# A change to a kernel

A Trainium2 kernel in raw Bass. Each change is traced through the code before it is run; then its result is given, and at the end why.

## The inputs

From the reference program:

~~~python
kernel_name = 'mk_decoder_preln_d1_seqx_r4_f1fa40'
~~~

The reference program's inputs, by name, type and shape:

~~~text
x: float32 [8, 256, 512]
ctx_2048: float32 [8, 256, 512]
mask_Bx1x2048_fk1: float32 [8, 1, 512]
L0_attn_W_qkv: float32 [8192, 512]
L0_attn_W_z: float32 [4096, 512]
L0_attn_W_b: float32 [32, 512]
L0_attn_W_a: float32 [32, 512]
L0_attn_conv_w: float32 [8192, 1, 4]
L0_attn_dt_bias: float32 [32]
L0_attn_A_log: float32 [32]
L0_attn_norm_w: float32 [128]
L0_attn_W_out: float32 [512, 4096]
L0_xattn_Wq: float32 [256, 256]
L0_xattn_bq: float32 [256]
L0_xattn_Wk: float32 [256, 256]
L0_xattn_bk: float32 [256]
L0_xattn_Wv: float32 [256, 256]
L0_xattn_bv: float32 [256]
L0_ffn_W1: float32 [2048, 512]
L0_ffn_W2: float32 [512, 2048]
L0_ffn_W3: float32 [2048, 512]
~~~

## The kernel

This version passes the check below. Parts that the changes do not touch are left out, as marked.

~~~python
from contextlib import ExitStack
import numpy as np
import concourse.bass as bass
from concourse import mybir
F32 = mybir.dt.float32
F32R = mybir.dt.float32r
F16 = mybir.dt.float16
ALU = mybir.AluOpType
ACT = mybir.ActivationFunctionType
AX_X = mybir.AxisListType.X
P = 128
BATCH, SEQ, HID = 8, 256, 512
TILES = BATCH * SEQ // P
TOK = BATCH * SEQ
KT = HID // P
HK, PV, TAPS = 16, 2, 4
NV = HK * PV
CHUNKS = 2 + 2 * PV
WIN = 512
NSEC = TOK // WIN
PIECES = CHUNKS + PV
# ... lines 22 to 29 left out
HC = HID // (2 * BATCH)
# ... lines 31 to 37 left out
class Event:
    def __init__(self, sem, per_round):
        self.sem, self.n = sem, per_round
    def wait(self, eng, rnd, idx):
        if isinstance(rnd, Section):
            eng.wait_ge(self.sem, rnd.head * (NSEC * self.n) + (rnd.k * self.n + idx + 1))
        else:
            eng.wait_ge(self.sem, rnd * self.n + (idx + 1))
    def wait_before(self, eng, rnd):
# ... lines 47 to 49 left out
        elif not isinstance(rnd, int) or rnd > 0:
# ... lines 51 to 62 left out
def layernorm_transposed(nc, tag, x_all, cols, xh, xl, prefetch=None):
    with ExitStack() as ctx:
# ... lines 65 to 80 left out
        if prefetch is not None:
# ... lines 82 to 85 left out
        def _(dve):
# ... lines 87 to 102 left out
            def lower_parts(r):
                for u in range(4):
                    i = r * 4 + u
                    dve.wait_ge(hi_done, i + 1)
                    dve.tensor_tensor(xl[:, :, bass.ds(i * P, P)],
                                      bank[u][:, :].rearrange("p (k t) -> p k t", k=KT),
                                      xh[:, :, bass.ds(i * P, P)].bitcast(F32), ALU.subtract).then_inc(lo_done, 1)
# ... lines 110 to 115 left out
        def _(act):
# ... lines 117 to 121 left out
            for i in range(TILES):
                act.wait_ge(turned, i + 1)
                act.activation(xh[:, :, bass.ds(i * P, P)],
                               bank[i % 4][:, :].rearrange("p (k t) -> p k t", k=KT), ACT.Copy).then_inc(hi_done, 1)
        @block.tensor
        def _(pe):
            def four(r):
                for u in range(4):
# ... lines 130 to 133 left out
                    for k in range(KT):
# ... lines 135 to 139 left out
def gates(nc, xh, xl, wab_d, gate_const, cols, beta, decay_rows):
    with ExitStack() as ctx:
        m = Memory(nc, ctx)
        w = m.sb("wab", [P, KT, 2 * NV])
        wh = m.sb("wab_hi", [P, KT, 2 * NV], F32R)
        wl = m.sb("wab_lo", [P, KT, 2 * NV], F32R)
# ... lines 146 to 168 left out
        def _(pe):
            pe.wait_ge(split, 2)
            for w in range(NSEC):
# ... lines 172 to 174 left out
                for k in range(KT):
                    for a, b in ((wh, xh), (wl, xh), (wh, xl)):
                        mm = pe.matmul(wide[w % 2][0:2 * NV, :], a[:, k, :], b[:, k, w * WIN:(w + 1) * WIN],
                                       start=(n == 0), stop=(n == 3 * KT - 1))
                        n += 1
                mm.then_inc(product, 1)
            for i in range(TILES):
                pe.wait_ge(taken, i * P // WIN + 1)
# ... lines 183 to 186 left out
            for i in range(TILES):
                j = i * P // WIN
                pe.transpose((wide + bank)[j][0:NV, (i * P) % WIN:(i * P) % WIN + P], decay[:, i, :], cols["ident"])\
# ... lines 190 to 214 left out
        def _(act):
            act.preload_act_table_set(LOG_EXP)
            for w in range(NSEC):
                act.wait_ge(product, w + 1)
                act.activation(gt[:, w * WIN:(w + 1) * WIN], wide[w % 2][0:2 * NV, :], ACT.Copy).then_inc(taken, 1)
# ... lines 220 to 229 left out
            act.activation(sp[:, :, :], sp[:, :, :], ACT.Ln, bias=cols["one"]).then_inc(astep, 1)
            for w in range(NSEC):
                act.wait_ge(rows_turned, (w + 1) * WIN // P)
                act.activation(gt[0:NV, w * WIN:(w + 1) * WIN], (wide + bank)[w][0:NV, :], ACT.Exp).then_inc(rows_done, 1)
def delta_net(nc, y_all, xh, xl, w_d, conv_w, cols, lmask, half_mask, beta, decay_rows):
    with ExitStack() as ctx:
        m = Memory(nc, ctx)
        NM = 2 * PV
        WIDE = 5
        WC = KT * P
        KEY, QUERY, VALUE, GATE = 0, 1, 2, 2 + PV
        w_raw = m.sb("w_raw", [P, RING, WC])
        w_hi = m.sb("w_hi", [P, CHUNKS, WC], F32R)
        w_lo = m.sb("w_lo", [P, CHUNKS, WC], F32R)
        wo_hi = m.sb("wo_hi", [P, PV, HID], F32R)
        wo_lo = m.sb("wo_lo", [P, PV, HID], F32R)
        cin = [m.sb(f"conv_in{i}", [P, 2, SEQ + TAPS - 1]) for i in range(2)]
        cv = [m.sb(f"conv_{n}", [P, WIN]) for n in ("k", "q", "v0", "v1")]
        ez = [m.sb(f"exp_z{p}", [P, WIN]) for p in range(PV)]
        sz = [m.sb(f"silu_z{p}", [P, WIN]) for p in range(PV)]
        ksq = m.sb("square", [P, WIN])
        krn = m.sb("rnorm", [P, WIN])
        kn = m.sb("k_normed", [P, WIN])
        v_t = m.sb("v_tok", [P, 2, NM * P])
        v_r = m.sb("rhs_rounded", [P, NM * P], F32R)
        tu0 = m.sb("t_and_u0", [P, 2 * NM * P], F16)
        beta_diag = m.sb("beta_diag", [P, NM, TRI + 2])
        dec = m.sb("decays", [P, NM, TRI + 2])
        a_t = m.sb("a_t", [P, NM, TRI])
        b_t = m.sb("b_t", [P, NM, TRI])
        a_n = m.sb("i_minus_a", [P, 2, NM * P], F16)
        ez16 = [e[:, :].bitcast(F16) for e in ez]
        W = NM * P
        H = W // 2
        pair = [tu0[:, :], ez16[1][:, 0:2 * W]]
        t_i, u_i = [x[:, 0:W] for x in pair], [x[:, W:2 * W] for x in pair]
        x_l = [[m.sb(f"x_l{c}_{lv}", [P, W], F16) for lv in range(1, LEVELS)] for c in range(2)]
        u_f = m.sb("u_final", [P, 2, NM * P], F32R)
        d0 = m.sb("delta_first", [P, NM * P], F32R)
        res = m.sb("residual", [P, NM * P], F32R)
        beta_s = m.sb("beta_section", [P, 4, PV])
        conv_t = m.sb("conv_w_section", [P, GATE * TAPS])
        delta = [v_t[:, c, :] for c in range(2)]
        g_hi, g_lo = [u_f[:, p, :] for p in range(PV)], [d0, res]
        osq = [ksq, kn]
        gat = [krn, ksq]
        pj = [m.ps(f"pj{i}") for i in range(2)]
        xp = [m.ps(f"xp{i}") for i in range(2)]
        tp, up = m.ps("tp"), m.ps("up")
        ms = [m.ps(f"ms{i}") for i in range(2)]
        tu_bank = (tp, ms[1])
        kq_bank, sum_bank = (ms[0], ms[1], up, ms[0]), (tp, ms[1])
        E = {}
        for name, n in dict(
                pj=4, cin=4, c3=4, cv=12, pz=2, ez=2, zc=2, e1=2, lz=2, rz=2, sz=2,
                beta_s=1, bd=8, conv_t=1,
                ksq=1, kssp=1, kss=1, kln=1, krn=1, kn=1, kq=4, dec=4,
                vt=2, vc=2, vr=1, at=4, bt=4, an=2, u0=2, t0=2,
                xp=2 * LEVELS - 2, xm=2 * (WIDE - 1), xa=6, tu=2 * LEVELS - 2, tc=2 * LEVELS - 2, uc=2,
                d0p=2, d0=2, rd0=2, rp=2, res=2, dp2=2, delta=2, cp=1, rhs1=1, rhs1r=1,
                op=2, osq=2, oss=2, oln=2, ors=2, g1=2, g2=2, ghi=2, glo=2, y=4, yadd=4).items():
            E[name] = m.event("e_" + name, n)
        w_loaded = [m.event(f"w_loaded{i}", 16 * PIECES // RING) for i in range(RING)]
        w_rounded, w_split = m.event("w_rounded", PIECES), m.event("w_split", PIECES)
        pads, ones_set = m.sem("pads"), m.sem("ones_set")
        rows_in = m.event("decay_rows_in", 32)
        ident, ident16, ones = cols["ident"], cols["ident16"], cols["ones"]
        block = ctx.enter_context(nc.Block())
        def by_mat(ap):
            return ap.rearrange("p (m t) -> p m t", m=NM)
        def mat(q):
            return slice(q * P, (q + 1) * P)
        def slot(q):
            return q % PV * 2 + q // PV
        def half(q):
            return slice(q * (P // 2), (q + 1) * (P // 2))
        def runs(ap, lv, odd=0):
            b = 1 << lv
            return ap.rearrange("p (n r) -> p n r", r=2 * b)[:, :, odd * b:(odd + 1) * b]
        def half_pair(c, lv):
# ... lines 310 to 317 stand in the diff
                    if j >= 2:
                        E["c3"].wait(pe, t, j - 2)
                elif j < VALUE:
                    E["vc"].wait(pe, s, j)
                elif j < GATE:
# ... lines 323 to 335 stand in the diff
            E["bt"].wait_before(pe, t)
            pe.matmul(ms[0][:, :], ones, ksq[:, :], start=True, stop=True).then_inc(E["kssp"].sem, 1)
        def pe_kq(pe, t, i):
            if i == 0:
                E["kn"].wait(pe, t, 0)
            if i == 2:
                E["cv"].wait(pe, t, QUERY * 3 + 2)
            if i == 3:
                E["at"].wait(pe, t, 1)
            bank, right, o = kq_bank[i], (kn, cv[QUERY])[i // 2], (i % 2) * SEQ
            pe.matmul(bank[:, 0:SEQ], kn[:, o:o + P], right[:, o:o + SEQ], start=True, stop=False,
                      skip_group_check=True)
            pe.matmul(bank[:, SEQ:TRI], kn[:, o + P:o + SEQ], right[:, o + P:o + SEQ], start=False, stop=True,
                      skip_group_check=True).then_inc(E["kq"].sem, 1)
        def pe_values(pe, s, c):
            if c == 0:
                E["cv"].wait(pe, s, (VALUE + PV - 1) * 3 + 2)
            E["zc"].wait_before(pe, s)
            for q in range(NM):
                o = (q // PV) * SEQ + c * P
                mm = pe.transpose(pj[c][:, mat(q)], cv[VALUE + q % PV][:, o:o + P], ident)
            mm.then_inc(E["vt"].sem, 1)
        def pe_out_norms(pe, s, p, more):
            E["osq"].wait(pe, s, p)
# ... lines 360 to 381 stand in the diff
                E["oln"].wait(pe, s + -1, c)
            for q in range(NM):
                mm = pe.matmul(tu_bank[c][:, mat(q)], u_i[c][:, mat(q)], ident16, start=(q == 0),
                               stop=(q == NM - 1), skip_group_check=True)
            mm.then_inc(E["t0"].sem, 1)
        def pe_x(pe, s, lv, c, after_out):
            E["tc"].wait(pe, s, 2 * (lv - 1) + c)
            if lv == 1 and after_out:
                E["g1"].wait(pe, s + -1, c)
            for q in range(NM):
                mm = pe.matmul(xp[c][:, half(q)], a_n[:, c, mat(q)], runs(t_i[c][:, mat(q)], lv),
                               start=(q == 0), stop=(q == NM - 1), skip_group_check=True)
            mm.then_inc(E["xp"].sem, 1)
        def pe_tu(pe, s, lv, c):
            if lv < WIDE:
                E["xm"].wait(pe, s, 2 * (lv - 1) + c)
            else:
                E["xa"].wait(pe, s, 2 * c + 1 if lv == WIDE else 4 + c)
            x = x_l[c][lv - 1]
            if lv < LEVELS - 1:
                for q in range(NM):
                    pe.matmul(tu_bank[c][:, half(q)], u_i[c][:, mat(q)], runs(x[:, mat(q)], lv), start=(q == 0),
                              stop=False, skip_group_check=True)
                for q in range(NM):
                    mm = pe.matmul(tu_bank[c][:, half(NM + q)], x[:, mat(q)], runs(u_i[c][:, mat(q)], lv, 1),
                                   start=False, stop=(q == NM - 1), skip_group_check=True)
            else:
                for q in range(NM):
                    mm = pe.matmul(tu_bank[c][:, mat(q)], x[:, mat(q)], u_i[c][:, mat(q)], start=(q == 0),
                                   stop=(q == NM - 1), skip_group_check=True)
            mm.then_inc(E["tu"].sem, 1)
        def pe_group(pe, bank, left, right, event):
            for q in range(NM):
                mm = pe.matmul(bank[:, mat(q)], left(q), right[:, mat(q)], start=(q == 0), stop=(q == NM - 1),
# ... lines 416 to 426 stand in the diff
                pe_out_norms(pe, s + -1, 0, True)
                pe_out_norms(pe, s + -1, 1, True)
            proj(KEY, 0)
# ... lines 430 to 450 stand in the diff
            if nxt:
                pe_norms(pe, s + 1)
            E["d0"].wait(pe, s, 0)
            pe_group(pe, xp[1], lambda q: a_t[:, q, 0:P], d0[:, :].bitcast(F32), "rp")
            proj(GATE, 0)
            E["res"].wait(pe, s, 0)
            pe_group(pe, tp, lambda q: u_f[:, 0, mat(q)], res, "dp2")
            proj(GATE, 1)
            E["delta"].wait(pe, s, 0)
            pe_group(pe, up, lambda q: a_t[:, q, P:SEQ], delta[0], "cp")
            E["uc"].wait(pe, s, 1)
            if nxt:
                pe_kq(pe, s + 1, 0)
                pe_kq(pe, s + 1, 1)
            E["rhs1r"].wait(pe, s, 0)
            pe_group(pe, xp[0], lambda q: u_f[:, 1, mat(q)], v_r, "d0p")
            proj(GATE + 1, 0)
            E["d0"].wait(pe, s, 1)
            pe_group(pe, xp[1], lambda q: a_t[:, q, SEQ:TRI], d0[:, :].bitcast(F32), "rp")
            proj(GATE + 1, 1)
            E["res"].wait(pe, s, 1)
            pe_group(pe, tp, lambda q: u_f[:, 1, mat(q)], res, "dp2")
            if nxt:
                pe_kq(pe, s + 1, 2)
                pe_kq(pe, s + 1, 3)
            E["delta"].wait(pe, s, 1)
            E["bt"].wait(pe, s, 3)
            for p in range(PV):
                for bl in range(2):
                    q = bl * PV + p
                    o = bl * SEQ
                    pe.matmul(xp[p][:, o:o + SEQ], delta[0][:, mat(q)], b_t[:, q, 0:SEQ],
                              start=(bl == 0), stop=False, skip_group_check=True)
                    mm = pe.matmul(xp[p][:, o + P:o + SEQ], delta[1][:, mat(q)],
                                   b_t[:, q, SEQ:TRI], start=False, stop=True, skip_group_check=True)
                mm.then_inc(E["op"].sem, 1)
# ... lines 487 to 494 stand in the diff
                pe_kq(pe, first, i)
        def pe_epilogue(pe, s, hk):
            for p in range(PV):
                pe_out_norms(pe, s, p, False)
            for i in range(4):
                pe_y(pe, s, hk, i, ("zc", s, 0))
        def act_conv(act, t, j):
            E["pj"].wait(act, t, j)
            if j < 2:
                E["cv"].wait_before(act, t)
            else:
                E["cv"].wait(act, t, (j - 2) * 3 + 2)
            (E["kq"], E["kq"], E["vt"], E["vt"])[j].wait_before(act, t)
            E["conv_t"].wait(act, t, 0)
            act.activation(cin[j % 2][:, :, TAPS - 1:],
                           pj[j % 2][:, :].rearrange("p (b t) -> p b t", b=2), ACT.Copy)\
               .then_inc(E["cin"].sem, 1)
            act.activation(cv[j][:, :], pj[j % 2][:, :], ACT.Copy,
                           scale=conv_t[:, j * TAPS + TAPS - 1:(j + 1) * TAPS])\
               .then_inc(E["c3"].sem, 1)
        def act_gate(act, s, p):
            E["pz"].wait(act, s, p)
            E["sz"].wait_before(act, s)
            act.activation(ez[p][:, :], pj[p][:, :], ACT.Exp, scale=-1.0).then_inc(E["ez"].sem, 1)
            E["g2"].wait_before(act, s)
            act.activation(sz[p][:, :], pj[p][:, :], ACT.Copy).then_inc(E["zc"].sem, 1)
        def act_sigmoid(act, s, p):
            E["e1"].wait(act, s, p)
            act.activation(ez[p][:, :], ez[p][:, :], ACT.Ln).then_inc(E["lz"].sem, 1)
            E["lz"].wait(act, s, p)
            act.activation(ez[p][:, :], ez[p][:, :], ACT.Exp, scale=-1.0).then_inc(E["rz"].sem, 1)
        def act_square(act, t, s):
            E["cv"].wait(act, t, KEY * 3 + 2)
            if s is not None:
                E["glo"].wait_before(act, s)
            act.activation(ksq[:, :], cv[KEY][:, :], ACT.Square).then_inc(E["ksq"].sem, 1)
        def act_norms(act, t):
            E["kss"].wait(act, t, 0)
            act.activation(krn[:, :], krn[:, :], ACT.Ln, scale=SS_SCALE).then_inc(E["kln"].sem, 1)
            E["kln"].wait(act, t, 0)
            act.activation(krn[:, :], krn[:, :], ACT.Exp, scale=-0.5, bias=cols["half_ln_scale"])\
               .then_inc(E["krn"].sem, 1)
        def act_out_norms(act, s, p):
            E["oss"].wait(act, s, p)
            act.activation(gat[p][:, :], sum_bank[p][:, :], ACT.Ln, scale=1.0 / P, bias=cols["rms_eps"])\
               .then_inc(E["oln"].sem, 1)
            E["oln"].wait(act, s, p)
            act.activation(gat[p][:, :], gat[p][:, :], ACT.Exp, scale=-0.5).then_inc(E["ors"].sem, 1)
        def act_out_squares(act, s):
            for p in range(PV):
                E["op"].wait(act, s, p)
                act.activation(osq[p][:, :], xp[p][:, :], ACT.Square).then_inc(E["osq"].sem, 1)
        def act_round_gated(act, s, p):
            E["g2"].wait(act, s, p)
            act.activation(g_hi[p][:, :], gat[p][:, :], ACT.Copy).then_inc(E["ghi"].sem, 1)
        def act_section(act, s, bp, hk, prev, nxt, first, more):
            if prev:
                act_out_squares(act, s + -1)
            for c in range(2):
                E["vt"].wait(act, s, c)
                act.activation(v_t[:, c, :], pj[c][:, :], ACT.Copy).then_inc(E["vc"].sem, 1)
            for p in range(PV):
                if prev:
                    act_out_norms(act, s + -1, p)
            for c in range(2):
                E["t0"].wait(act, s, c)
                if c == 1:
                    E["sz"].wait_before(act, s)
                act.activation(t_i[c], tu_bank[c][:, :], ACT.Copy).then_inc(E["tc"].sem, 1)
            if nxt:
                act_conv(act, s + 1, KEY)
            for lv in range(1, LEVELS):
                if lv >= WIDE:
                    for c in range(2):
                        act_x(act, s, lv, c)
                for c in range(2):
                    E["tu"].wait(act, s, 2 * (lv - 1) + c)
                    if lv < LEVELS - 1:
                        act.activation(half_pair(c, lv),
                                       tu_bank[c][:, :].rearrange("p (a n i) -> p a n i", a=2, i=1 << lv), ACT.Copy)\
# ... lines 575 to 577 left out
                if lv in (1, 2, 3) and nxt:
                    act_conv(act, s + 1, QUERY + lv - 1)
                if lv == 1 and prev:
                    for p in range(PV):
                        act_round_gated(act, s + -1, p)
                if lv == 4:
                    E["vc"].wait(act, s, 0)
                    act.activation(v_r[:, :], v_t[:, 0, :], ACT.Copy).then_inc(E["vr"].sem, 1)
                    if bp == 2 and more:
                        for j in (VALUE, VALUE + 1):
                            E["pj"].wait(act, s + 1, j)
                            act_weights(act, hk + 1, j)
                    if bp == 0 and not first:
                        for j in (GATE, GATE + 1):
                            E["pz"].wait(act, s + -1, j - GATE)
                            act_weights(act, hk, j)
                if lv == 3 and bp == 2 and more:
                    for j in (KEY, QUERY):
                        E["pj"].wait(act, s + 1, j)
                        act_weights(act, hk + 1, j)
                if lv == 1 and bp == 1 and not first:
# ... lines 599 to 601 left out
                if lv == 5 and nxt:
# ... lines 603 to 605 left out
            if nxt:
# ... lines 607 to 610 left out
            if nxt:
# ... lines 612 to 615 left out
            if nxt:
# ... lines 617 to 620 left out
        def piece(j):
            return (w_hi[:, j, :], w_lo[:, j, :]) if j < CHUNKS else (wo_hi[:, j - CHUNKS, :], wo_lo[:, j - CHUNKS, :])
        def act_weights(act, hk_w, j):
            w_loaded[j % RING].wait(act, hk_w, 16 * (j // RING) + 15)
            act.activation(piece(j)[0], w_raw[:, j % RING, :], ACT.Copy).then_inc(w_rounded.sem, 1)
        def dve_weights(dve, hk_w, j):
            w_rounded.wait(dve, hk_w, j)
            hi, lo = piece(j)
            dve.tensor_tensor(lo, w_raw[:, j % RING, :], hi.bitcast(F32), ALU.subtract).then_inc(w_split.sem, 1)
# ... lines 630 to 637 left out
        def act_beta(act, t, q):
# ... lines 639 to 641 left out
            for c in range(2):
                o = c * (SEQ + 1) + 1
                act.activation(beta_diag[:, slot(q), o:o + P], ident, ACT.Copy,
                               scale=beta_s[:, 2 * (q // PV) + c, q % PV:q % PV + 1]).then_inc(E["bd"].sem, 1)
        def act_prologue(act):
            first = Section(0, 0)
            act.wait_ge(pads, 5)
            for q in range(NM):
                act_beta(act, first, q)
            for j in range(RING):
                act_weights(act, 0, j)
            for j in range(GATE):
                act_conv(act, first, j)
            for j in range(RING, PIECES):
                act_weights(act, 0, j)
            act_square(act, first, None)
            act_norms(act, first)
        def act_epilogue(act, s, hk):
            act_out_squares(act, s)
            for p in range(PV):
                act_out_norms(act, s, p)
            for p in range(PV):
                act_round_gated(act, s, p)
        def dve_beta(dve, s, bp, hk):
            E["bd"].wait_before(dve, s)
            dve.tensor_scalar(beta_s[:, :, :], beta[:, 4 * bp:4 * bp + 4, bass.ds(hk * PV, PV)], 1.0, None, ALU.mult)\
               .then_inc(E["beta_s"].sem, 1)
        def dve_conv_weights(dve, t, hk):
            E["cv"].wait_before(dve, t)
            E["c3"].wait_before(dve, t)
            dve.tensor_scalar(conv_t[:, :], conv_w[:, bass.ds(hk * (GATE * TAPS), GATE * TAPS)], 1.0, None, ALU.mult)\
               .then_inc(E["conv_t"].sem, 1)
        def dve_conv(dve, t, j, between=()):
            for tap in (2, 1, 0):
                if tap == 2:
                    E["conv_t"].wait(dve, t, 0)
                    E["cin"].wait(dve, t, j)
                    E["c3"].wait(dve, t, j)
# ... lines 680 to 702 left out
        def dve_table(dve, t, b, c, out, kq, done, after):
            E["kq"].wait(dve, t, kq)
            E["dec"].wait(dve, t, b * PV + PV - 1)
            sl = (slice(0, SEQ), slice(SEQ, TRI))[c]
            o = c + after
            dve.tensor_tensor(out[:, b * PV:(b + 1) * PV, sl], dec[:, b:NM:2, sl.start + o:sl.stop + o],
                              kq_bank[kq][:, sl].unsqueeze(1).to_broadcast([P, PV, sl.stop - sl.start]), ALU.mult)\
# ... lines 710 to 712 left out
        def dve_b(dve, s, prev):
            if prev:
                E["op"].wait(dve, s + -1, PV - 1)
# ... lines 716 to 718 left out
        def dve_gated_rest(dve, s, p):
            E["ghi"].wait(dve, s, p)
            dve.tensor_tensor(g_lo[p][:, :], gat[p][:, :], g_hi[p][:, :].bitcast(F32), ALU.subtract)\
# ... lines 722 to 735 left out
        def dve_gated(dve, s):
            for p in range(PV):
# ... lines 738 to 740 left out
            for p in range(PV):
# ... lines 742 to 744 left out
        def dve_y(dve, s, bp, i):
            E["y"].wait(dve, s, i)
            E["yadd"].wait_before(dve, s)
            dve.tensor_tensor(y_all[:, 4 * bp + i, :], y_all[:, 4 * bp + i, :], pj[i % 2][:, :],
                              ALU.add).then_inc(E["yadd"].sem, 1)
# ... lines 750 to 759 left out
        def dve_section(dve, s, bp, hk, prev, nxt, first, more):
            t, nhk, nbp = s + 1, (nxt or (0, 0))[0], (nxt or (0, 0))[1]
            dve_inverse(dve, s)
            dve_b(dve, s, prev)
            if prev:
                dve_gated(dve, s + -1)
            if nxt:
                dve_conv_weights(dve, t, nhk)
                dve_beta(dve, t, nbp, nhk)
            for lv in range(1, LEVELS):
                if lv in (5, 6) and prev:
                    dve_y(dve, s + -1, prev[1], 2 * lv - 9)
# ... lines 772 to 778 left out
                if lv in (2, 3) and prev:
                    dve_gated_rest(dve, s + -1, lv - 2)
                if lv in (2, 3) and bp == 1 and not first:
                    dve_weights(dve, hk, CHUNKS + lv - 2)
                if lv == 4 and prev:
                    dve_y(dve, s + -1, prev[1], 0)
                if lv < 5 and nxt:
                    dve_conv(dve, t, lv - 1)
                if lv == 4 and bp == 2 and more:
                    dve_weights(dve, hk + 1, KEY)
                    dve_weights(dve, hk + 1, QUERY)
                if lv == 5 and prev:
                    dve_y(dve, s + -1, prev[1], 2)
                if lv == 5 and bp == 0 and not first:
                    dve_weights(dve, hk, GATE)
                    dve_weights(dve, hk, GATE + 1)
                if lv == 5 and bp == 2 and more:
                    dve_weights(dve, hk + 1, VALUE)
                    dve_weights(dve, hk + 1, VALUE + 1)
            dve_rest(dve, s, 0)
            if nxt:
                dve_norm_guard(dve, t)
            dve_residual(dve, s, 0)
            if nxt:
# ... lines 803 to 805 left out
            if nxt:
# ... lines 807 to 811 left out
            if nxt:
# ... lines 813 to 815 left out
            if nxt:
                dve_a(dve, t, 0, 0)
            dve_residual(dve, s, 1)
            if nxt:
# ... lines 820 to 824 left out
            if nxt:
# ... lines 826 to 828 left out
        def dve_prologue(dve):
            first = Section(0, 0)
            dve.wait_ge(pads, 4)
            dve.wait_ge(ones_set, 2 * (LEVELS - 1))
            dve_conv_weights(dve, first, 0)
            dve_beta(dve, first, 0, 0)
            for j in range(RING):
                dve_weights(dve, 0, j)
            for j in range(GATE):
                dve_conv(dve, first, j)
            for j in range(RING, PIECES):
                dve_weights(dve, 0, j)
            dve_norm_guard(dve, first)
            dve_normed(dve, first)
            for q in range(NM):
                dve_decays(dve, first, q)
            for b in range(2):
                for c in range(2):
                    dve_a(dve, first, b, c)
        def dve_epilogue(dve, s, hk):
            dve_gated(dve, s)
            for p in range(PV):
# ... lines 851 to 853 left out
        def run(eng, prologue, section, epilogue):
            def head(hk, first, last):
                for bp in range(NSEC):
                    prev = (hk, bp - 1) if bp else None if first else (hk - 1, NSEC - 1)
                    nxt = (hk, bp + 1) if bp < NSEC - 1 else None if last else (hk + 1, 0)
                    section(eng, Section(hk, bp), bp, hk, prev, nxt, first, not last)
# ... lines 860 to 863 left out
        def load_weights(sp, hk, pieces):
            for j in pieces:
                if j >= RING:
                    w_split.wait(sp, hk, j - RING)
                elif hk:
                    w_split.wait(sp, hk - 1, j + PIECES - RING)
                sp.dma_start(w_raw[:, j % RING, :], w_d[hk, j]).then_inc(w_loaded[j % RING].sem, 16)
        def load_decays(sp, hk, bp):
            if hk or bp:
                E["at"].wait(sp, hk * NSEC + bp - 1, 3)
                E["bt"].wait(sp, hk * NSEC + bp - 1, 3)
            else:
                sp.wait_ge(pads, 4)
            rows = decay_rows[bp, hk * PV:(hk + 1) * PV, :].rearrange("p (b t) -> (p b) t", b=2).unsqueeze(0)
# ... lines 878 to 880 left out
        def _(sp):
# ... lines 882 to 884 left out
            for hk in range(HK):
                for bp in range(1, NSEC):
                    load_decays(sp, hk, bp)
# ... lines 888 to 895 left out
        def _(pool):
# ... lines 897 to 903 left out
            for hk in range(HK):
                for bp in range(NSEC):
                    s = hk * NSEC + bp
                    for p in range(PV):
# ... lines 908 to 943 left out
HH = XH // 2
# ... lines 945 to 950 left out
def cross_attention(nc, x_all, cols, a, down_parts):
    with ExitStack() as ctx:
# ... lines 953 to 977 left out
        half = m.sb("x_half", [P, 2])
        RP = 8
# ... lines 980 to 998 left out
        E = {n: m.event("x_" + n, k) for n, k in dict(
            tn=2, src=32, mb=16, mr4=16, mbq=1, mval=2, mhi=2, mhs=2, mst=2,
            pq=1, pk=1, pv=1, full=2, hi=2, lo=2, vsb=1, vz=2, st0=16 * 10, st1=16 * 10,
# ... lines 1002 to 1012 left out
        def _(sp):
            for dst, key in ((wq[:, :, :], "x_wq"), (wk[:, :, :], "x_wk"), (wv[:, :, :], "x_wv"),
                             (bqk[:, :, :], "x_bqk"), (bv[:, :], "x_bv"), (sel[:, :], "x_sel"),
                             (mcol[:, :, :], "mask_col"), (half[:, :], "x_half")):
# ... lines 1017 to 1022 left out
            def load(b, first):
                if not first:
# ... lines 1025 to 1032 left out
            def parts(u, f, side):
                E["hi"].wait(sp, u, side)
                sp.dma_start(parts_d[f, side, 0], qk_hi[side][:, :].bitcast(F32)).then_inc(E["sw"].sem, 16)
                E["lo"].wait(sp, u, side)
                sp.dma_start(parts_d[f, side, 1], qk_lo[side][:, :].bitcast(F32)).then_inc(E["sw"].sem, 16)
            def stack(u, f, e, before):
                if before is not None:
                    E["s2"].wait(sp, before, 16 * e + 15)
                elif u:
# ... lines 1042 to 1044 left out
                for r in range(4):
                    for side, dst in ((0, qs[f]), (1, ks[f])):
                        part = (r >> 1) if side == 0 else (r & 1)
                        sp.dma_start(dst[r * XD:(r + 1) * XD, e:HH:2, :].bitcast(F32),
                                     parts_d[f, side, part].rearrange("(j e d) t -> e d j t", e=2, d=XD)[e])\
                            .then_inc(done.sem, 16)
            def stack_masks(b, f, e):
                done = E["st0"] if e == 0 else E["st1"]
                E["mst"].wait(sp, b, 1)
                for side, dst in ((0, qs[f]), (1, ks[f])):
                    sp.dma_start(dst[R_MASK:R_MASK + 4, e:HH:2, :].bitcast(F32),
                                 mst[:, side, :].bitcast(F32).unsqueeze(1).to_broadcast([4, QD, HID]))\
# ... lines 1057 to 1065 left out
            def start():
                load_mask(0)
                load(0, True)
                for side in range(2):
                    parts(0, 0, side)
# ... lines 1071 to 1073 left out
                for side in range(2):
                    parts(1, 1, side)
# ... lines 1076 to 1100 left out
        def pe_queries(pe, u, b, f):
# ... lines 1102 to 1106 left out
            for k in range(2):
                mm = pe.matmul(pb[:, :], wq[:, k, f * P:(f + 1) * P], tn[:, k, :], start=(k == 0), stop=(k == 1))
            mm.then_inc(E["pq"].sem, 1)
        def pe_keys(pe, u, b, f):
            E["full"].wait(pe, u, 0)
            E["src"].wait(pe, b, 31)
            for k in range(2):
                mm = pe.matmul(pb[:, :], wk[:, k, f * P:(f + 1) * P], src[:, k, :], start=(k == 0), stop=(k == 1))
            mm.then_inc(E["pk"].sem, 1)
        def pe_down_weights(pe, u, b, f, has1, has2):
# ... lines 1117 to 1120 left out
            elif has1:
# ... lines 1122 to 1126 left out
        def pe_source_values(pe, f, keys_before):
# ... lines 1128 to 1132 left out
            for st in range(4):
                for k in range(2):
                    mm = pe.matmul(pb[:, st * P:(st + 1) * P], src[:, k, st * P:(st + 1) * P],
                                   wv[:, k, f * P:(f + 1) * P], start=(st == 0 and k == 0),
                                   stop=(st == 3 and k == 1), skip_group_check=True)
            mm.then_inc(E["pv"].sem, 1)
        def pe_pass1(pe, u, f, n):
            if n == 0:
                E["st0"].wait(pe, u, 16 * 10 - 1)
            elif n == 16:
# ... lines 1143 to 1170 left out
        def pe_values(pe, u, f, k):
# ... lines 1172 to 1177 left out
            for j in range(QD):
                mm = pe.matmul(av[e][32 * j:32 * j + 32, :], vz[f][:, st, 2 * j + e, :], pt[:, (4 * k + j) % RP, :],
                               start=(st == 0), stop=(st == 3))
            mm.then_inc(E["av"].sem, 1)
        def pe_denominators(pe, u, t):
            if t == 0:
                E["oc"].wait(pe, u, 1)
            for e in range(2):
                c = 16 * (1 - e)
                mm = pe.matmul(turn[:, 2 * P + t * HH + e:2 * P + (t + 1) * HH:2], nb[e][:, t * P:(t + 1) * P],
                               cols["ident"][:, c:P:32], start=(t == 0 and e == 0), stop=(t == 3 and e == 1),
                               skip_group_check=True)
            if t == 3:
                mm.then_inc(E["dt"].sem, 1)
        def pe_spread(pe, u, t):
            if t == 0:
                E["rt"].wait(pe, u, 0)
            mm = pe.matmul(pb[:, t * P:(t + 1) * P], rt[:, t, :, :].rearrange("p h d -> p (h d)"), cols["ident"],
                           start=(t == 0), stop=(t == 3), skip_group_check=True)
            if t == 3:
                mm.then_inc(E["rx"].sem, 1)
# ... lines 1199 to 1212 left out
        def pe_unit(pe, u, b, f, has1, has2):
            for n in range(STEPS):
# ... lines 1215 to 1218 left out
                elif has1:
# ... lines 1220 to 1223 left out
                elif n % 4 == 1 and not is_first(u):
# ... lines 1225 to 1235 left out
                elif n in (11, 19, 27) and has1:
# ... lines 1237 to 1255 left out
        def act_part(act, u, i):
            E["full"].wait(act, u, i)
            E["sw"].wait_before(act, u)
            act.activation(qk_hi[i][:, :], qk_full[i][:, :], ACT.Copy).then_inc(E["hi"].sem, 1)
# ... lines 1260 to 1299 left out
        def act_unit(act, u, b, f, has1, has2):
            for n in range(STEPS):
# ... lines 1302 to 1308 left out
                elif n in (0, 4) and not is_first(u):
# ... lines 1310 to 1317 left out
                elif n == 3:
                    act_max(act, u, 3)
                elif n == 5:
                    act_max_out(act, u, 3)
                elif n == 12:
                    act_max_in(act, u, f, 3)
                elif n in (11, 19, 27) and has1:
                    act_max(act, u + 1, n // 8 - 1)
                elif n in (13, 21, 29) and has1:
                    act_max_out(act, u + 1, n // 8 - 1)
                elif n in (20, 28) and has1:
# ... lines 1329 to 1340 left out
        def dve_target(dve, b, first):
            if not first:
# ... lines 1343 to 1351 left out
        def dve_masked(dve, u, b, f, i):
            E[("pq", "pk")[i]].wait(dve, u, 0)
            E["lo"].wait_before(dve, u)
# ... lines 1355 to 1364 left out
        def dve_maximum(dve, u, n):
# ... lines 1366 to 1369 left out
            elif i == 0 and not is_first(u):
# ... lines 1371 to 1395 left out
        def dve_unit(dve, u, b, f, has1, has2):
            for n in range(STEPS):
# ... lines 1398 to 1400 left out
                elif has1:
# ... lines 1402 to 1404 left out
                elif n in (12, 20, 28) and has1:
# ... lines 1406 to 1423 left out
        def pool_mask(pool, b, first):
            E["mr4"].wait(pool, b, 15)
            if not first:
# ... lines 1427 to 1441 left out
        def pool_rest(pool, u, i):
            E["hi"].wait(pool, u, i)
            E["sw"].wait_before(pool, u)
            pool.tensor_tensor(qk_lo[i][:, :], qk_full[i][:, :], qk_hi[i][:, :].bitcast(F32), ALU.subtract)\
                .then_inc(E["lo"].sem, 1)
        def pool_values(pool, u, b, f, before):
            E["vsb"].wait(pool, u, 0)
            if before is not None:
# ... lines 1450 to 1456 left out
        def pool_mix(pool, u):
            E["oc"].wait(pool, u, 1)
            E["o"].wait_before(pool, u)
            pool.tensor_scalar(nm[:, :], nb[0][:, :], half[:, 0:1], None, ALU.mult).then_inc(E["mix"].sem, 1)
            E["x"].wait_before(pool, u)
            pool.tensor_scalar(rd[:, :], nb[1][:, :], half[:, 1:2], None, ALU.mult).then_inc(E["mix"].sem, 1)
# ... lines 1463 to 1522 left out
FG = 4
def feed_forward(nc, x_all, xh, xl, wd_hi, wd_lo, wd_in, load_down, a):
    with ExitStack() as ctx:
        m = Memory(nc, ctx)
        NW = TOK // WIN
        raw = m.sb("f_raw", [P, 2, KT * P])
        w_hi = m.sb("f_w_hi", [P, FG, 2, KT * P], F32R)
        w_lo = m.sb("f_w_lo", [P, FG, 2, KT * P], F32R)
        sg = m.sb("f_silu", [P, WIN])
        hid = sg
        h_hi = [m.sb(f"f_hid_hi{i}", [P, WIN], F32R) for i in range(2)]
        h_lo = [m.sb(f"f_hid_lo{i}", [P, WIN], F32R) for i in range(2)]
        gp, lp = [m.ps(f"f_gate{i}") for i in range(2)], [m.ps(f"f_lin{i}") for i in range(2)]
        acc = [m.ps(f"f_acc{i}") for i in range(4)]
        E = {n: m.event("f_" + n, k) for n, k in dict(gp=FG, lp=FG, sg=FG, hid=FG, hhi=FG, hlo=FG, down=FG,
                                                      out=4).items()}
# ... lines 1539 to 1543 left out
        def _(sp):
            def load(g, first):
                for j in range(2 * FG):
                    if j >= 2:
                        w_split.wait(sp, g, 2 * (j - 2) + 1)
                    elif not first:
# ... lines 1550 to 1557 left out
        def _(pool):
            def split(g, first):
                for j in range(2 * FG):
                    w_loaded[j % 2].wait(pool, g, 16 * (j // 2) + 15)
                    if not first:
                        E["lp"].wait(pool, g * NW - 1, j // 2)
                    hi, lo = w_hi[:, j // 2, j % 2, :], w_lo[:, j // 2, j % 2, :]
                    pool.tensor_copy(hi, raw[:, j % 2, :]).then_inc(w_split.sem, 1)
                    w_split.wait(pool, g, 2 * j)
                    pool.tensor_tensor(lo, raw[:, j % 2, :], hi.bitcast(F32), ALU.subtract).then_inc(w_split.sem, 1)
# ... lines 1568 to 1570 left out
        def pe_up(pe, g, r, w, c):
# ... lines 1572 to 1577 left out
            for j, bank in ((0, gp), (1, lp)):
                n = 0
                for k in range(KT):
                    for p, q in ((w_hi, xh), (w_hi, xl), (w_lo, xh)):
                        mm = pe.matmul(bank[c % 2][:, :], p[:, c, j, k * P:(k + 1) * P],
                                       q[:, k, w * WIN:(w + 1) * WIN], start=(n == 0), stop=(n == 3 * KT - 1))
                        n += 1
                mm.then_inc(E["gp" if j == 0 else "lp"].sem, 1)
        def pe_down(pe, g, r, c):
# ... lines 1587 to 1590 left out
            for t in range(4):
                n = 0
                for p, q in ((h_hi, wd_hi), (h_hi, wd_lo), (h_lo, wd_hi)):
                    mm = pe.matmul(acc[t][:, :].rearrange("p (u j) -> p u j", j=HC),
# ... lines 1595 to 1597 left out
            mm.then_inc(E["down"].sem, 1)
        @block.tensor
        def _(pe):
            def group(g, last):
                for w in range(NW):
                    r = g * NW + w
                    for c in range(FG):
                        if c < FG - 1:
                            pe_up(pe, g, r, w, c + 1)
                        elif w < NW - 1:
                            pe_up(pe, g, r + 1, w + 1, 0)
                        elif not last:
# ... lines 1610 to 1655 left out
def build(nc, a):
    with ExitStack() as ctx:
# ... lines 1658 to 1665 left out
        with ExitStack() as attn:
# ... lines 1667 to 1669 left out
            xh = ma.sb("xh", [P, KT, TOK], F32R)
            xl = ma.sb("xl", [P, KT, TOK], F32R)
            beta = ma.sb("beta", [P, TILES, NV])
            conv_w = ma.sb("conv_w", [P, HK * 4 * TAPS])
            decay_rows = nc.dram_tensor("decay_by_head", [NSEC, NV, WIN], F32).ap()
# ... lines 1675 to 1677 left out
            with ExitStack() as c0:
# ... lines 1679 to 1694 left out
                def _(dve):
# ... lines 1696 to 1703 left out
                    for lv in range(1, LEVELS):
                        half = lmask32[:, lv, :].rearrange("p (b r) -> p b r", r=2 << lv)[:, :, 0:1 << lv]
                        dve.tensor_copy(half_mask[:, lv - 1, :].rearrange("p (b i) -> p b i", i=1 << lv), half)\
                           .then_inc(made, 1)
                    dve.wait_ge(made, 6 + LEVELS)
            with nc.cleanup_on_exit():
                layernorm_transposed(nc, "ln1_", y_all, cols, xh, xl)
            with nc.cleanup_on_exit():
                gates(nc, xh, xl, a["w_ab"], gate_const, cols, beta, decay_rows)
            delta_net(nc, y_all, xh, xl, a["w_in"], conv_w, cols, lmask, half_mask,
# ... lines 1714 to 1716 left out
        with ExitStack() as ffn:
# ... lines 1718 to 1729 left out
            xh = mf.sb("fxh", [P, KT, TOK], F32R)
            xl = mf.sb("fxl", [P, KT, TOK], F32R)
            with ExitStack():
                layernorm_transposed(nc, "ln3_", y_all, cols, xh, xl, prefetch)
            feed_forward(nc, y_all, xh, xl, wd_hi, wd_lo, wd_in, load_down, a)
# ... lines 1735 to 1743 left out
def host_layout(i):
# ... lines 1745 to 1755 left out
    parts = [wq[nk:2 * nk].reshape(HK, 1, P, HID), wq[:nk].reshape(HK, 1, P, HID),
             wq[2 * nk:].reshape(HK, PV, P, HID), i["L0_attn_W_z"].reshape(HK, PV, P, HID)]
    w = np.concatenate(parts, 1).reshape(HK, CHUNKS, P, KT, P)
    w_in = np.ascontiguousarray(w.transpose(0, 1, 4, 3, 2)).reshape(HK, CHUNKS, P, KT * P)
    cw = i["L0_attn_conv_w"].reshape(-1, TAPS)
    cparts = [cw[nk:2 * nk].reshape(HK, 1, P, TAPS), cw[:nk].reshape(HK, 1, P, TAPS),
              cw[2 * nk:].reshape(HK, PV, P, TAPS)]
    conv = np.concatenate(cparts, 1).transpose(2, 0, 1, 3).reshape(P, HK * 4 * TAPS)
    w_out = i["L0_attn_W_out"].reshape(HID, HK, PV, P).transpose(1, 2, 3, 0)
    w_in = np.concatenate([w_in, w_out], 1)
    w_ab = np.concatenate([i["L0_attn_W_b"], i["L0_attn_W_a"]], 0).reshape(2 * NV, KT, P).transpose(2, 1, 0)
# ... lines 1767 to 1777 left out
    w13 = np.stack([i["L0_ffn_W1"], i["L0_ffn_W3"]]).reshape(2, FC, P, KT, P).transpose(1, 0, 4, 3, 2)
    d["f_w13"] = w13.reshape(2 * FC, P, KT * P)
# ... lines 1780 to 1798 left out
~~~

## The check

Each version is built for the chip and then run in the instruction-level simulator with its race detector on. The run must end, and the outputs must be finite and agree with the reference within bounds. A version can fail by a data race, a semaphore race, a deadlock, NaN or inf, wrong values, a read of memory that it has not written, or a refusal by the build. The simulator fills memory that was never written with NaN and refuses most reads of bytes that still belong to an earlier tile.

## Change 1, to the kernel above

~~~diff
--- before.py
+++ after.py
@@ -310,8 +310,8 @@
             b, at = 1 << lv, pair[c]
             return bass.AP(tensor=at.tensor, offset=at.offset,
                            ap=[list(at.ap[0]), [W + b, 2], [2 * b, H // b], [1, b]])
-        def pe_project(pe, t, bp, j, hk_w, s, half):
-            if half == 0:
+        def pe_project(pe, t, bp, j, hk_w, s, lo, hi):
+            if lo == 0:
                 if bp == 0:
                     w_split.wait(pe, hk_w, j)
                 if s is None:
@@ -323,13 +323,12 @@
                     E["c3"].wait(pe, t, j - 2)
                 elif not s.is_first():
                     E["yadd"].wait(pe, s + -1, j - 2)
-            n = 2 * 3 * half
-            for k in (2 * half, 2 * half + 1):
-                for a, b in ((w_hi, xh), (w_hi, xl), (w_lo, xh)):
-                    mm = pe.matmul(pj[j % 2][:, :], a[:, j, k * P:(k + 1) * P],
-                                   b[:, k, bp * WIN:(bp + 1) * WIN], start=(n == 0), stop=(n == 3 * KT - 1))
-                    n += 1
-            if half == 1:
+            for n in range(lo, hi):
+                k = n // 3
+                a, b = ((w_hi, xh), (w_hi, xl), (w_lo, xh))[n % 3]
+                mm = pe.matmul(pj[j % 2][:, :], a[:, j, k * P:(k + 1) * P],
+                               b[:, k, bp * WIN:(bp + 1) * WIN], start=(n == 0), stop=(n == 3 * KT - 1))
+            if hi == 3 * KT:
                 mm.then_inc(E["pj" if j < GATE else "pz"].sem, 1)
         def pe_norms(pe, t):
             E["ksq"].wait(pe, t, 0)
@@ -360,22 +359,23 @@
             if more:
                 E["at"].wait(pe, s + 1, 3)
             pe.matmul(sum_bank[p][:, :], ones, osq[p][:, :], start=True, stop=True).then_inc(E["oss"].sem, 1)
-        def pe_y(pe, s, hk, i, bank_read):
-            if i == 0:
+        def pe_y(pe, s, hk, i, bank_read, lo=0, hi=3 * PV):
+            if i == 0 and lo == 0:
                 E["ghi"].wait(pe, s, 1)
                 E["glo"].wait(pe, s, 1)
                 w_split.wait(pe, hk, PIECES - 1)
-            if i < 2:
-                E[bank_read[0]].wait(pe, bank_read[1], bank_read[2] + i)
-            else:
-                E["yadd"].wait(pe, s, i - 2)
-            n = 0
-            for p in range(PV):
-                for a, b in ((g_hi, wo_hi), (g_hi, wo_lo), (g_lo, wo_hi)):
-                    mm = pe.matmul(pj[i % 2][:, :], a[p][:, i * P:(i + 1) * P], b[:, p, :], start=(n == 0),
-                                   stop=(n == 3 * PV - 1))
-                    n += 1
-            mm.then_inc(E["y"].sem, 1)
+            if lo == 0:
+                if i < 2:
+                    E[bank_read[0]].wait(pe, bank_read[1], bank_read[2] + i)
+                else:
+                    E["yadd"].wait(pe, s, i - 2)
+            for n in range(lo, hi):
+                p = n // 3
+                a, b = ((g_hi, wo_hi), (g_hi, wo_lo), (g_lo, wo_hi))[n % 3]
+                mm = pe.matmul(pj[i % 2][:, :], a[p][:, i * P:(i + 1) * P], b[:, p, :], start=(n == 0),
+                               stop=(n == 3 * PV - 1))
+            if hi == 3 * PV:
+                mm.then_inc(E["y"].sem, 1)
         def pe_first(pe, s, c, after_out):
             E["u0"].wait(pe, s, c)
             if after_out:
@@ -416,11 +416,35 @@
                                skip_group_check=True)
             mm.then_inc(E[event].sem, 1)
         def pe_section(pe, s, bp, hk, prev, nxt, first, more):
-            def proj(j, half):
+            def proj(j, half=None, lo=0, hi=3 * KT):
+                if half is not None:
+                    lo, hi = 3 * KT // 2 * half, 3 * KT // 2 * (half + 1)
                 if j >= GATE:
-                    pe_project(pe, s, bp, j, hk, s, half)
+                    pe_project(pe, s, bp, j, hk, s, lo, hi)
                 elif nxt:
-                    pe_project(pe, s + 1, nxt[1], j, nxt[0], s, half)
+                    pe_project(pe, s + 1, nxt[1], j, nxt[0], s, lo, hi)
+            def out(i, lo, hi):
+                if prev:
+                    pe_y(pe, s + -1, prev[0], i, ("c3", s + 1, VALUE) if nxt else ("vc", s, 0), lo, hi)
+            def fill(lv, side):
+                if lv in (1, 2):
+                    proj(lv, side)
+                elif lv == 3:
+                    proj(VALUE + 1, lo=6 * side, hi=6 + 5 * side)
+                elif (lv, side) == (4, 0):
+                    proj(VALUE + 1, lo=11)
+                    out(0, 0, 6)
+                elif (lv, side) == (4, 1):
+                    out(1, 0, 4)
+                elif (lv, side) == (5, 0):
+                    out(1, 4, 6)
+                    out(2, 0, 2)
+                elif (lv, side) == (5, 1):
+                    out(2, 2, 6)
+                elif (lv, side) == (6, 0):
+                    out(3, 0, 4)
+                else:
+                    out(3, 4, 6)
             pe_values(pe, s, 0)
             pe_values(pe, s, 1)
             if prev:
@@ -430,21 +454,13 @@
             pe_first(pe, s, 0, prev)
             pe_first(pe, s, 1, prev)
             proj(KEY, 1)
-            gap = {1: (lambda: proj(QUERY, 0), lambda: proj(QUERY, 1)),
-                   2: (lambda: proj(VALUE, 0), lambda: proj(VALUE, 1)),
-                   3: (lambda: proj(VALUE + 1, 0), lambda: proj(VALUE + 1, 1))}
-            if prev:
-                for i in range(2):
-                    gap[4 + i] = tuple(lambda k=2 * i + k: pe_y(pe, s + -1, prev[0], k, ("c3", s + 1, VALUE) if nxt else
-                                                          ("vc", s, 0)) for k in range(2))
             for lv in range(1, LEVELS):
-                a, b = gap.get(lv, (lambda: None,) * 2)
                 pe_x(pe, s, lv, 0, prev)
                 pe_x(pe, s, lv, 1, prev)
-                a()
+                fill(lv, 0)
                 pe_tu(pe, s, lv, 0)
                 pe_tu(pe, s, lv, 1)
-                b()
+                fill(lv, 1)
             E["uc"].wait(pe, s, 0)
             E["vr"].wait(pe, s, 0)
             pe_group(pe, xp[0], lambda q: u_f[:, 0, mat(q)], v_r, "d0p")
@@ -487,8 +503,7 @@
         def pe_prologue(pe):
             first = Section(0, 0)
             for j in range(GATE):
-                for half in range(2):
-                    pe_project(pe, first, 0, j, 0, None, half)
+                pe_project(pe, first, 0, j, 0, None, 0, 3 * KT)
             pe_norms(pe, first)
             E["kss"].wait(pe, first, 0)
             for i in range(4):
~~~

### Trace

1. The diff, hunk by hunk.
- Hunk 1: `pe_project` takes `lo, hi` instead of `half`; its waits are now gated by `lo == 0`.
- Hunk 2: the matmul loop into `pj[j % 2]` runs over `range(lo, hi)`; the increment of `pj`/`pz` is gated by `hi == 3 * KT`.
- Hunk 3: `pe_y` takes `lo, hi`; waits on `ghi`, `glo`, `w_split`, `bank_read`, `yadd` sit at `lo == 0`, the increment of `y` at `hi == 6`. It writes `pj[i % 2]` and reads `g_hi`, `g_lo`, `wo_hi`, `wo_lo`.
- Hunk 4: new `proj`, `out`, `fill` in `pe_section`.
- Hunk 5: the `gap` table is removed; `fill(lv, 0)` and `fill(lv, 1)` take its place.
- Hunk 6: the prologue projects each `j` in one call `0, 12`.

2. Hunks 1, 2, 6. KT = 4, so a group is n = 0..11. With `k = n // 3` and `n % 3`, the operand order equals the old one. `proj(j, half)` gives `3*4//2*half`: (0,6) and (6,12), the old halves. The prologue issues the same twelve matmuls, with waits first and one increment last. The epilogue's `pe_y` defaults `0, 6` reproduce the old body. Instruction streams outside `fill` are unchanged.

3. LEVELS. Its definition is left out. The printed counts fix it: `xa=6`, waited as `2 * c + 1 if lv == WIDE else 4 + c`, covers lv 5 (indices 0..3) and lv 6 (4, 5) only. Blocks of `1 << 6` doubled give 128 = P. So LEVELS = 7 and lv runs 1..6; the `else` of `fill` is reached only at (6,1).

4. Coverage in `fill`. QUERY = 1, VALUE = 2, so `proj(lv, side)` for lv 1, 2 matches the old table. For j = 3: (3,0) gives lo 0, hi 6; (3,1) gives lo 6, hi 11; (4,0) gives lo 11, hi 12, and increments `pj`. For `out`: i=0 is 0..6; i=1 is 0..4, 4..6; i=2 is 0..2, 2..6; i=3 is 0..4, 4..6. Each group has one start, one stop, one set of waits and one increment. The counts `pj=4` and `y=4` per section hold.

5. Open groups across other matmuls. Does a foreign `start` clear the bits of an open group? The Trainium skill, page "PSUM — Partial Sum Buffer", states that a first matmul clears bits only in the bank holding its output. Between the pieces run `pe_x` (into `xp`) and `pe_tu` (into `tp`, `ms[1]`). In `pj[1]`: j=3 closes at (4,0), i=1 opens (4,1), closes (5,0), i=3 opens (6,0). In `pj[0]`: i=0 at (4,0), i=2 opens (5,0), closes (5,1). No two groups overlap in a bank. `out(1,0,4)` waits `c3` (s+1, 3), which follows ACT's two reads of `pj[1]`.

6. Delayed `pj` index 3: deadlock? It now comes after `pe_x(4,0)` and `pe_x(4,1)`. These wait `tc` index 6 and 7, from ACT's lv-3 copies, which precede `act_conv(act, s + 1, 3)` in ACT's order. So `pe_x(4, c)` does not depend on that `act_conv`. Then `out(0,0,6)` waits `c3` (s+1, 2), issued at ACT lv 2, and `glo` index 1 from DVE lv 3. `pe_tu(4, c)` waits `xm`, from DVE's lv-4 lines (772 to 778, left out), ahead of which stands `dve_conv(t, 2)` needing only `c3` index 2. At `bp == 2`, ACT's lv-3 weights wait `pj` indices 0, 1, long done. No cycle forms.

7. Delayed `y`: deadlock? `y` 0 at (4,0), 1 at (5,0), 2 at (5,1), 3 at (6,1). DVE order: lv 4 `dve_y(0)`; lv 5 head `dve_y(1)` (2·5−9); lv 5 tail `dve_y(2)`; lv 6 head `dve_y(3)`. At lv ≥ WIDE `pe_tu` waits `xa`, written by `act_x` on ACT, whose body is left out; `xm=2 * (WIDE - 1)` shows DVE serves lv 1..4 only. `out(2,0,2)` waits `yadd` 0, behind DVE's `xm` of lv 4, available. `out(3,0,4)` waits `yadd` 1, which needs `y` 1, issued at (5,0). `dve_y(3)` waits for (6,1), which follows `pe_tu(6, c)`; the printed lines make those themselves wait on ACT's `xa` only, and `out(3,0,4)` ahead of them on `yadd` 1, which DVE raises before `dve_y(3)`. ACT's weights at lv 4 wait on `w_loaded`, unchanged. PE's later `proj(GATE + 1, 0)` waits `yadd` 3, as before.

8. Later reads of `g_hi`, `g_lo`. `g_hi[p]` is `u_f[:, p, :]`, `g_lo` is `[d0, res]`. The last read was at (5,1), before `pe_x(6)`; it is now at (6,1): n=4 is p=1, `(g_hi, wo_lo)`, reading `u_f[:, 1, 384:512]`; n=5 reads `res[:, 384:512]`. At (6,0), n=0..3 read `u_f[:, 0]`, `d0`, `u_f[:, 1]`, before `pe_tu(6, c)`. Who writes these names next? `res` and `d0` are written after `rp` and `d0p`, PE increments issued after (6,1); the Trainium skill, page "PSUM — Partial Sum Buffer", states matmuls complete in program order, so those are closed.

9. `u_f`. PE reads `u_f[:, c]` as the final inverse after `E["uc"].wait`, `uc=2`. ACT's loop waits `E["tu"].wait(act, s, 2 * (lv - 1) + c)` and branches on `lv < LEVELS - 1`; the other arm (575 to 577) is left out, three lines, of which one ends the statement above. The only printed fit for `uc` and "u_final" is that arm: the copy of `tu_bank[c]` into `u_f[:, c, :]` after `tu` index 10 + c. In the passing version `tu` 11 followed every `pe_y` read. Now `tu` 11 is raised by `pe_tu(6,1)`, and matmul n=4 of `out(3,4,6)` issues after it, reading `u_f[:, 1, 384:512]`. ACT's write of `u_f[:, 1, :]` is released by that same increment. PE's `E["uc"].wait(pe, s, 0)` comes after the read, and the diff adds no ACT wait on `y` 3. Read and write are unordered. For c=0, the reads at (6,0) precede `tu` 10 and are ordered.

10. Weights. `wo_hi`/`wo_lo` are rewritten at `bp == 1` lv 1..3, after the previous section's reads; their ACT wait is left out. With `bp == 2`, `act_weights(hk + 1, 3)` waits `pj` index 3, which still marks the last read of `w_hi[:, 3]`. No space or operand changes.

11. Weighing. Counts, groups and wait cycles close. The remaining fault is step 9: a write-after-read on `u_f[:, 1]` between ACT's final copy and PE's moved matmul, first met in section 1, the first with `prev`. The writer's line is unprinted, but the aliasing and the printed `tu` wait point to it; an existing wait there on `y` would be redundant in the passing code and cannot be confirmed. A data race reported by the detector is the forecast, ahead of wrong values.

Verdict before the run: it fails with a data race (chance of passing: 7 in 100).

### Result

The version failed with a data race.

~~~text
RaceCondition: Single-core race (core 0)
WRITE(u_final) without proper synchronization with prior op READ(u_final) which is PE instruction #695, but this WRITE is only synchronized with PE instructions through #694.
Prior Instruction I-10409 :  PE Matmult out=[dt.float32@pj1_set:[[512, 128], [1, 512]]] in=[dt.float32r@wo_lo_set+512:[[1024, 128], [1, 512]], dt.float32r@u_final_set+896:[[1024, 128], [1, 128]]] start_tensor_calc=False stop_tensor_calc=False tile_size=(128, 128) tile_position=(0, 0) 
Current Instruction I-1641 : ACT Activation wait:S[e_tu]>=24 out=[dt.float32r@u_final_set+512:[[1024, 128], [1, 512]]] in=[dt.float32@ms1_set:[[512, 128], [1, 512]], 0, 1, 0] func=ActivationFunctionType.Copy  update:S[e_uc]++1
~~~

## Why change 1 failed

Another version passed the same check. Against the failing version:

~~~diff
--- before.py
+++ after.py
@@ -442,9 +442,9 @@
                 elif (lv, side) == (5, 1):
                     out(2, 2, 6)
                 elif (lv, side) == (6, 0):
-                    out(3, 0, 4)
-                else:
-                    out(3, 4, 6)
+                    out(3, 0, 6)
+                elif nxt:
+                    pe_norms(pe, s + 1)
             pe_values(pe, s, 0)
             pe_values(pe, s, 1)
             if prev:
@@ -464,14 +464,13 @@
             E["uc"].wait(pe, s, 0)
             E["vr"].wait(pe, s, 0)
             pe_group(pe, xp[0], lambda q: u_f[:, 0, mat(q)], v_r, "d0p")
-            if nxt:
-                pe_norms(pe, s + 1)
+            proj(GATE, lo=0, hi=4)
             E["d0"].wait(pe, s, 0)
             pe_group(pe, xp[1], lambda q: a_t[:, q, 0:P], d0[:, :].bitcast(F32), "rp")
-            proj(GATE, 0)
+            proj(GATE, lo=4, hi=8)
             E["res"].wait(pe, s, 0)
             pe_group(pe, tp, lambda q: u_f[:, 0, mat(q)], res, "dp2")
-            proj(GATE, 1)
+            proj(GATE, lo=8)
             E["delta"].wait(pe, s, 0)
             pe_group(pe, up, lambda q: a_t[:, q, P:SEQ], delta[0], "cp")
             E["uc"].wait(pe, s, 1)
~~~

The moved read is n = 4 of `out(3, 4, 6)`. There `p = n // 3` is 1 and the pair is `(g_hi, wo_lo)`. Since `g_hi[1]` is `u_f[:, 1, :]`, the matmul reads columns 384:512, offset 512 + 384 = 896: I-10409 on `u_final_set+896`.

That call is `fill(6, 1)`, issued after `pe_tu(pe, s, 6, 1)`. ScalarE's I-1641 copies `ms1` into `u_final_set+512` and waits only `e_tu>=24`: section 1, 12 increments a section, index 11. The message states the rule: that wait covers PE instructions through #694, and the read is #695. The write-after-read on the alias is unordered.

In the original kernel the last `pe_y` ran at level 5, ahead of level 6's `pe_tu`. Matmuls complete in program order, as cited in step 8, so the `tu` increment covered those reads.

The repair's `out(3, 0, 6)` at `(6, 0)` puts all six matmuls ahead of both level-6 `pe_tu` calls. This restores the ordering and is a real cure. The repair's other lines move `pe_norms` to `(6, 1)` and split `proj(GATE)` in three; neither reads `u_f`.

A chip is exposed too (not run): the Trainium skill, page "Trainium Architecture — The Big Picture", says engines synchronize only through semaphores, so the matmul could take inverse values in place of `g_hi`, depending on timing.

The trace in hindsight. The forecast was right. Step 9 decided it, naming n = 4, `u_f[:, 1, 384:512]` and `tu` index 11, and step 11 named section 1; the message matches each. It inferred ScalarE's writer from left-out lines; I-1641 confirms that writer and shows no wait on `y`.

Step 6 is false in "needing only `c3` index 2": `dve_conv(t, 2)` also waits on `conv_t` index 0 and `cin` index 2. `act_conv` waits on `conv_t` index 0 and raises `cin` index 2 before it raises `c3` index 2, so no cycle follows. Step 7 is incomplete in "wait on `w_loaded`, unchanged": at `bp == 2` the lv-4 weights also wait on `pj` indices 2 and 3, and the change delays index 3. ScalarE has already waited on that index in `act_conv` at lv 3, so no cycle follows there either.

Steps 3, 7, 8 and 10 rested on left-out lines: `LEVELS`, `act_x`, the writers of `d0` and `res`, and the `wo_hi` wait. `e_tu>=24` fits `LEVELS` = 7.

To carry over. When matmuls are moved later in an engine's stream, look up what their operands alias (here `g_hi` is `u_f`) and find the next writer of those bytes. Check that the increment this writer waits on is still issued after the moved read.
